# A change to a kernel

A Trainium2 kernel in raw Bass. Each change is traced through the code before it is run; then its result is given, and at the end why.

## The inputs

The reference program's inputs, by name, type and shape:

~~~text
x: float32 [6250, 256]
src: int32 [100000]
dst: int32 [100000]
edge_type_8: int32 [100000]
L0_gnn_W1: float32 [256, 128]
L0_gnn_b1: float32 [128]
L0_gnn_W2: float32 [128, 256]
L0_gnn_b2: float32 [256]
L0_ffn_router_w: float32 [8, 256]
L0_ffn_w1: float32 [8, 256, 256]
L0_ffn_b1: float32 [8, 256]
L0_ffn_w2: float32 [8, 256, 256]
L0_ffn_b2: float32 [8, 256]
L1_gnn_W: float32 [8, 256, 256]
L1_gnn_attn_src: float32 [8, 32]
L1_gnn_attn_dst: float32 [8, 32]
L1_ffn_Wr: float32 [256, 8]
L1_ffn_br: float32 [8]
L1_ffn_W1: float32 [8, 256, 512]
L1_ffn_b1: float32 [8, 512]
L1_ffn_W2: float32 [8, 512, 256]
L1_ffn_b2: float32 [8, 256]
L1_ffn_gamma: float32 [256]
L1_ffn_beta: float32 [256]
~~~

## The kernel

This version passes the check below. Parts that the changes do not touch are left out, as marked.

~~~python
from contextlib import ExitStack
import concourse.bass as bass
from concourse import mybir
ALU = mybir.AluOpType
ACT = mybir.ActivationFunctionType
F32 = mybir.dt.float32
BF16 = mybir.dt.bfloat16
I32 = mybir.dt.int32
AX = mybir.AxisListType.X
P = 128
NODES = 6250
D = 256
KD = D // P
HID = 128
EDGES = 100000
TYPES = 8
HEADS = 8
HD = D // HEADS
EXPERTS = 8
FF = 512
NT = -(-NODES // P)
NPAD = NT * P
ET = -(-EDGES // P)
STEPS = -(-(ET + NT - 1) // 16) * 16
ETP = ET + 2
SCH = -(-(STEPS + 8) // P)
PSTEPS = SCH * P
TURNS = STEPS // 16
HALVES = ETP // 8
# ... lines 30 to 33 left out
ROW = D + HEADS
GT = 7
NG = NT // GT
GH = GT * P // 2
HW = HD + 1
SBS = 16
# ... lines 40 to 46 left out
CAPACITY = float(-(-NODES * 5 // (4 * EXPERTS)))
class Count:
    def __init__(self, ctx, nc, name):
        self.sem = ctx.enter_context(nc.semaphore(name))
        self.base = 0
    def lift(self, engine):
        engine.sem_inc(self.sem, 1)
        self.base = 1
    def after(self, n):
        self.base += n
class Tally:
    def __init__(self, engine, counts, start=0):
        self.engine, self.sem, self.start, self.base, self.n = engine, counts.sem, start, counts.base, 0
    def up(self):
        self.n += 1
        return 1
    def value(self):
        return self.base + self.start + self.n
def load_registers(engine, name, row, start, count, top=None):
    regs = [engine.alloc_register(f"{name}_{engine.engine.name}_{q}") for q in range(count)]
    engine.load(regs, row[0:1, bass.ds(start, count)])
    return regs if top is None else [engine.snap(r, min_val=0, max_val=top) for r in regs]
def first_two(c, prob, iota8m, one1, one2, top1, top2, idx1, idx2, tmp, n):
    v = c.engine
    shape = [prob.shape[0], n, 8]
    def wide(x):
        return x.unsqueeze(2).to_broadcast(shape)
    def pick(src, top, idx, one):
        v.tensor_reduce(top, src, AX, ALU.max).then_inc(c.sem, c.up())
# ... lines 76 to 80 left out
        v.tensor_reduce(idx, tmp, AX, ALU.min).then_inc(c.sem, c.up())
# ... lines 82 to 88 left out
def gnn_ffn_kernel(nc, x, src, dst, typ, src_e, dst_first, dst_firsts, g_w1, g_b1, g_w2, g_b2, m_rw, m_w1, m_b1,
# ... lines 90 to 92 left out
    def sb(name, shape, dt=F32, where=ctx):
        return where.enter_context(nc.sbuf_tensor(name, shape, dt))
    def sig(name):
        return Count(ctx, nc, name)
    with ctx:
        t_gcn = [nc.dram_tensor(f"t_gcn{k}", (NPAD, HID), F32, kind="Internal").ap() for k in range(2)]
# ... lines 99 to 108 left out
        xs = xs_flat.rearrange("p (n f) -> p n f", f=D)
# ... lines 110 to 112 left out
        dloc = sb("dloc", [P, PSTEPS])
        typf = sb("typf", [P, PSTEPS])
        joined = sb("joined", [1, PSTEPS])
        through = sb("through", [1, PSTEPS])
# ... lines 117 to 119 left out
        iota = sb("iota", [P, P])
# ... lines 121 to 124 left out
        dinv = sb("dinv", [P, NT])
        bn6 = sb("bn6", [P, NT, 6])
        mean = sb("mean", [P, NT])
        rstd = sb("rstd", [P, NT])
        lntmp = sb("lntmp", [P, NT])
        stage = sb("stage", [P, 32], I32)
        psum = ctx.enter_context(nc.psum_tensor("psum", [P, 8, 512], F32))
        ps = [psum[:, b, :] for b in range(8)]
# ... lines 133 to 137 left out
        s_pe = sig("s_pe")
        s_row = [sig(f"s_row{j}") for j in range(RB * SBS)]
        s_stage = sig("s_stage")
        s_used = sig("s_used")
        s_hot = sig("s_hot")
        s_added = sig("s_added")
        s_ld = [sig(f"s_ld{j}") for j in range(4)]
        s_same = sig("s_same")
        s_a, s_b, s_c, s_d, s_e, s_f = (sig(f"s_{k}") for k in "abcdef")
        with nc.Block() as b:
            @b.vector
            def _(v):
                for s in (s_pool, s_dve, s_act, s_pe, s_stage, s_used, s_hot, s_added, s_a, s_b, s_c, s_d, s_e, s_f):
                    s.lift(v)
        gcn_rows = ctx.enter_context(ExitStack())
        idx1 = sb("idx1", [P, ETP], I32, gcn_rows)
# ... lines 154 to 157 left out
        w1 = sb("w1", [P, KD, HID], F32, gcn_rows)
        b1 = sb("b1", [P, HID], F32, gcn_rows)
        b2 = sb("b2", [P, D], F32, gcn_rows)
        firsts_i = sb("firsts_i", [P, -(-ETP // P)], I32, gcn_rows)
        def build_hot(v, buf, start, ramp, n=8):
            return v.tensor_tensor(buf, dloc[:, bass.ds(start, n)].unsqueeze(2).to_broadcast([P, n, P]),
                                   ramp.unsqueeze(1).to_broadcast([P, n, P]), ALU.is_equal)
        with ExitStack() as ph:
            acc = big[:, 0:NT * HID].rearrange("p (n f) -> p n f", f=HID)
            wide_acc = big[:, 0:(NT + GROUP - 1) * HID].rearrange("p (n f) -> p n f", f=HID)
            hot_at = (NT + GROUP - 1) * HID
            hot = [big[:, hot_at + k * 8 * P:hot_at + (k + 1) * 8 * P].rearrange("p (s e) -> p s e", e=P) for k in range(2)]
            xn, xnt = ([big[:, hot_at + k * D:hot_at + (k + 1) * D] for k in range(m, m + 4)] for m in (0, 4))
            kcmp = big[:, hot_at:hot_at + SCH * ETP].rearrange("p (c e) -> p c e", e=ETP)
            GW = GT * P
            FT = -(-ETP // P)
# ... lines 174 to 184 stand in the diff
                step_i = sb("step_i", [P, SCH], I32, dg)
                nid_i = sb("nid_i", [P, NT], I32, dg)
# ... lines 187 to 193 stand in the diff
                n128 = sb("n128", [P, SCH], F32, dg)
                raw = [[sb(f"raw{k}_{c}", [P, P], I32, dg) for c in range(SCH)] for k in range(3)]
                rowf = [[sb(f"rowf{k}_{c}", [P, P], F32, dg) for c in range(2)] for k in range(6)]
                same = sb("same", [P, SCH, LINK], F32, dg)
# ... lines 198 to 203 stand in the diff
                zeros_b = sb("zeros_b", [1, P], BF16, dg)
                tile_of = sb("tile_of", [P, NT], I32, dg)
                rows = sb("rows", [P, NT, P], I32, dg)
                below = sb("below", [P, 2, NT + 1], F32, dg)
                prev = sb("prev", [P, 2, P], F32, dg)
                @b.sync
                def _(sp):
# ... lines 211 to 213 left out
                    for g in range(NG):
                        sp.dma_start(xs[:, g * GT:(g + 1) * GT, :], xr[:, g * GT:(g + 1) * GT, :]).then_inc(s_got[g].sem, 16)
                    sp.dma_start(idx1[:], src_e).then_inc(s_ld[0].sem, 16)
                    sp.dma_start(w1[:], g_w1.rearrange("(k p) f -> p k f", p=P)).then_inc(s_in.sem, 16)
                    sp.dma_start(gw2[:], g_w2).then_inc(s_in.sem, 16)
                    sp.dma_start(b1[:], g_b1.to_broadcast([P, HID])).then_inc(s_in.sem, 16)
                    sp.dma_start(b2[:], g_b2.to_broadcast([P, D])).then_inc(s_in.sem, 16)
# ... lines 221 to 224 left out
                    for g in range(NG):
                        n = slice(g * GT, (g + 1) * GT)
                        sp.wait_ge(s_wide.sem, s_wide.base + g + 1)
                        sp.dma_start(rows_of[:, n, :], acc[:, n, :]).then_inc(s_out.sem, 16)
# ... lines 229 to 233 left out
                def _(g):
                    g.iota(iota_i[:], [[1, P]], base=0, channel_multiplier=0).then_inc(s_pool.sem, 1)
                    g.iota(pcol_i[:], [[0, 1]], base=0, channel_multiplier=1).then_inc(s_pool.sem, 1)
                    g.iota(nodes_i, [[1, GW]], base=0, channel_multiplier=0).then_inc(s_pool.sem, 1)
                    g.iota(tile_i, [[1, ETP]], base=0, channel_multiplier=0).then_inc(s_pool.sem, 1)
                    g.iota(step_i[:], [[P, SCH]], base=0, channel_multiplier=1).then_inc(s_pool.sem, 1)
                    g.iota(nid_i[:], [[P, NT]], base=0, channel_multiplier=1).then_inc(s_pool.sem, 1)
                    def last_rows(p):
                        g.wait_ge(s_tile.sem, s_tile.base + 2 * p + 2)
                        for n in range(p * GT, (p + 1) * GT):
                            g.indirect_dma_start(out=rows[:, n, :], out_offset=None, in_=dst,
                                                 in_offset=bass.IndirectOffsetOnAxis(ap=tile_of[:, n:n + 1], axis=0)
                                                 ).then_inc(s_rows[p].sem, 16)
# ... lines 247 to 256 left out
                def _(v):
                    c = Tally(v, s_dve)
                    def begin(p):
                        for f in range(FT):
                            i = p * FT + f
                            if i >= 4:
                                v.wait_ge(s_counted.sem, s_counted.base + i - 3)
                            v.tensor_scalar(began[i % 4][:], nodes, first[:, f:f + 1], None, ALU.is_ge).then_inc(s_a.sem, 1)
                        v.wait_ge(s_a.sem, s_a.base + p * FT + FT)
                        v.tensor_scalar(first[:], first[:], -float(GW), None, ALU.add).then_inc(s_stage.sem, 1)
                        v.wait_ge(s_stage.sem, s_stage.base + p + 2)
# ... lines 268 to 274 stand in the diff
                        v.wait_ge(s_row[k].sem, s_row[k].base + 48)
                        if k >= 2:
                            v.wait_ge(s_act.sem, s_act.base + k - 1)
                        r, q = [raw[m][k][:] for m in range(3)], [rowf[m][k % 2][:] for m in range(6)]
# ... lines 279 to 284 left out
                        v.scalar_tensor_tensor(q[4], q[0], float(P - 1), q[4], ALU.is_le, ALU.mult).then_inc(c.sem, c.up())
                        v.wait_ge(c.sem, c.value())
                        v.scalar_tensor_tensor(q[5], q[1], 1.0, q[4], ALU.add, ALU.mult).then_inc(c.sem, c.up())
                        v.wait_ge(c.sem, c.value())
                        v.scalar_tensor_tensor(near[:, k, :], q[0], 1.0, q[4], ALU.add, ALU.mult).then_inc(c.sem, c.up())
                        v.tensor_tensor(same[:, k, 1:P], q[5][:, 1:P], q[5][:, 0:P - 1], ALU.is_equal).then_inc(c.sem, c.up())
# ... lines 291 to 296 stand in the diff
                    v.tensor_copy(iota[:], iota_i[:]).then_inc(c.sem, c.up())
                    v.tensor_copy(pcol[:], pcol_i[:]).then_inc(c.sem, c.up())
                    v.tensor_copy(stepf[:], step_i[:]).then_inc(c.sem, c.up())
                    v.tensor_copy(nid[:], nid_i[:]).then_inc(c.sem, c.up())
                    v.memset(ones[:], 1.0).then_inc(c.sem, c.up())
                    v.memset(ones_b[:], 1.0).then_inc(c.sem, c.up())
                    v.memset(zeros_b[:], 0.0).then_inc(c.sem, c.up())
                    v.memset(same[:, :, 0:1], 1.0).then_inc(s_c.sem, 1)
                    v.memset(same[:, :, P:LINK], 1.0).then_inc(s_c.sem, 1)
                    v.memset(below[:, :, 0:1], 0.0).then_inc(c.sem, c.up())
# ... lines 307 to 310 left out
                    v.tensor_scalar(ident[:], iota[:], pcol[:, 0:1], None, ALU.is_equal).then_inc(c.sem, c.up())
                    v.tensor_scalar(iota8m[:], iota[:, 0:8], -8.0, None, ALU.add).then_inc(c.sem, c.up())
                    v.tensor_scalar(minus_p[:], pcol[:], -1.0, -1.0, ALU.mult, ALU.add).then_inc(s_c.sem, 1)
                    v.tensor_scalar(first_i, first_i, float(NT - 1), None, ALU.min).then_inc(c.sem, c.up())
# ... lines 315 to 323 left out
                    begin(0)
                    v.wait_ge(s_pe.sem, s_pe.base + 1)
                    v.tensor_copy(kall[:, 0:392], ps[0][:, 0:392]).then_inc(c.sem, c.up())
                    v.tensor_copy(kall[:, 392:ETP], ps[1][:, 0:ETP - 392]).then_inc(c.sem, c.up())
# ... lines 328 to 334 stand in the diff
                    v.tensor_tensor(nf[:], stepf[:], tf[:], ALU.subtract).then_inc(c.sem, c.up())
                    v.tensor_copy(ti[:], tf[:]).then_inc(c.sem, c.up())
# ... lines 337 to 347 stand in the diff
                            v.bn_stats(bn6[:, n, :], xs[:, n, :]).then_inc(c.sem, c.up())
                    v.wait_ge(c.sem, c.value())
                    me, mo, ve, vo = (bn6[:, :, k] for k in (1, 4, 2, 5))
                    v.tensor_tensor(mean[:], me, mo, ALU.add).then_inc(c.sem, c.up())
                    v.tensor_tensor(lntmp[:], me, mo, ALU.subtract).then_inc(c.sem, c.up())
                    v.tensor_tensor(rstd[:], ve, vo, ALU.add).then_inc(c.sem, c.up())
                    v.wait_ge(c.sem, c.value())
                    v.tensor_scalar(mean[:], mean[:], 0.5, None, ALU.mult).then_inc(c.sem, c.up())
                    v.tensor_tensor(lntmp[:], lntmp[:], lntmp[:], ALU.mult).then_inc(c.sem, c.up())
                    v.wait_ge(c.sem, c.value())
                    v.scalar_tensor_tensor(rstd[:], lntmp[:], D / 4.0, rstd[:], ALU.mult, ALU.add).then_inc(c.sem, c.up())
                    v.wait_ge(c.sem, c.value())
                    v.tensor_scalar(rstd[:], rstd[:], 1.0 / D, EPS, ALU.mult, ALU.add).then_inc(s_norm.sem, 1)
# ... lines 361 to 374 stand in the diff
                        "p (h s) -> p h s", s=8)[:, :, 0]).then_inc(c.sem, c.up())
                    v.memset(big[:, NT * HID:(NT + GROUP - 1) * HID], 0.0).then_inc(c.sem, c.up())
                    v.wait_ge(s_act.sem, s_act.base + SCH)
                    v.tensor_scalar(past[:], slot[:], 911.0, None, ALU.mult).then_inc(c.sem, c.up())
# ... lines 379 to 381 left out
                    v.wait_ge(c.sem, c.value())
                    v.tensor_scalar(past[:], past[:], 16, None, ALU.arith_shift_right).then_inc(c.sem, c.up())
                    v.wait_ge(c.sem, c.value())
                    v.scalar_tensor_tensor(slot[:], past[:], -float(RING), slot[:], ALU.mult, ALU.add).then_inc(c.sem, c.up())
# ... lines 386 to 425 stand in the diff
                        t.wait_ge(s_d.sem, s_d.base + k + 1)
                        if k >= 1:
                            t.wait_ge(s_act.sem, s_act.base + k)
                        for m in range(2):
# ... lines 430 to 434 left out
                    def turn(n):
                        t.wait_ge(s_used.sem, s_used.base + n + 1)
                        if n >= 2:
                            t.wait_ge(s_added.sem, s_added.base + n - 1)
                        for k in range(KD):
                            m = t.transpose(ps[n % 2][:, k * P:(k + 1) * P], xn[n % 4][:, k * P:(k + 1) * P], ident[:])
# ... lines 441 to 458 stand in the diff
                        if n < NT and n % GT == 0:
                            turn_tables(n // GT)
                        if n < NT:
# ... lines 462 to 467 stand in the diff
                    m.then_inc(s_deg.sem, 1)
                @b.scalar
                def _(a):
                    def keep_tables(k):
                        a.wait_ge(s_pe.sem, s_pe.base + k + 2)
                        w = slice(k * P, (k + 1) * P)
                        for m, o in enumerate((dloc, typf)):
                            a.copy(o[:, w], ps[2][:, m * P:(m + 1) * P]).then_inc(s_b.sem, 1)
                        for m, o in enumerate((onward, through)):
                            a.copy(o[:, w], ps[2][0:1, (m + 2) * P:(m + 3) * P]).then_inc(s_b.sem, 1)
                        a.copy(slot[:, w], ps[3][0:1, 2 * P:3 * P]).then_inc(s_b.sem, 1)
                        a.copy(idx3[:, w], ps[3][:, 0:P]).then_inc(s_b.sem, 1)
                        a.copy(nrow[:, w], ps[3][0:1, P:2 * P]).then_inc(s_b.sem, 1)
                        a.wait_ge(s_b.sem, s_b.base + 7 * (k + 1))
# ... lines 482 to 500 stand in the diff
                    a.activation(deg[:], deg[:], ACT.Sqrt).then_inc(s_deg.sem, 1)
            s_ld[0].after(16)
            s_ld[2].after(16)
            s_ld[3].after(16)
# ... lines 505 to 511 left out
            s_tile.after(2 * NG)
# ... lines 513 to 516 left out
            s_same.after(32)
            s_out.after(16 * NG)
            s_wide.after(NG)
            for k in range(SCH):
                s_row[k].after(48)
# ... lines 522 to 528 stand in the diff
            for conv in range(2):
                with nc.Block() as b, ExitStack() as cv:
                    ring = sb(f"ring{conv}", [P, RING, HID], F32, cv)
                    def sums(q):
                        bank = 2 * (q % 2)
                        return psum[:, bank:bank + 2, :].rearrange("p b (r f) -> p (b r) f", f=HID)
                    @b.gpsimd
                    def _(g):
                        freed_to = g.alloc_register(f"freed{conv}")
                        freed_at = g.alloc_register(f"freed_at{conv}")
                        for p in range(HALVES):
                            if p >= HALF_RING:
                                g.load([freed_to], freed[0:1, p:p + 1])
                                g.reg_alu(freed_at, freed_to, 0, ALU.max)
                                g.wait_ge(s_used.sem, s_used.base + g.snap(freed_at, min_val=0, max_val=STEPS))
# ... lines 544 to 549 left out
                    def _(sp):
                        for p in range(HALVES):
                            sp.wait_ge(s_row[p % HALF_RING].sem, s_row[p % HALF_RING].base + 128 * (p // HALF_RING + 1))
                            sp.sem_inc(s_c.sem, 1)
                    def ended_by(q):
                        return 0 if q < HALVES else min(GROUP * q + GROUP - ETP + 1, NT)
                    if conv == 0:
                        @b.scalar
                        def _(a):
# ... lines 559 to 562 left out
                            for q in range(HALVES, 2 * TURNS):
                                n = slice(ended_by(q - 1), ended_by(q))
                                a.wait_ge(s_d.sem, s_d.base + q - HALVES + 1)
                                a.dma_start(rows_of[:, n, :], acc[:, n, :]).then_inc(s_out.sem, 16)
                            a.wait_ge(s_out.sem, s_out.base + 16 * (2 * TURNS - HALVES))
                    @b.tensor
                    def _(t):
# ... lines 570 to 573 left out
                        for q in range(2 * TURNS):
# ... lines 575 to 581 left out
                            if q >= 2:
                                t.wait_ge(s_added.sem, s_added.base + q - 1)
                            for i in range(2):
                                t.matmul(ps[2 * (q % 2) + i][:], zero_row[0:1, 0:P], zero_row[:], start=True, stop=False, skip_group_check=True)
                            t.wait_ge(s_hot.sem, s_hot.base + q + 1)
                            t.wait_ge(s_c.sem, s_c.base + landed + 1)
                            for j in range(8):
                                m = t.matmul(sums(q)[:, to[j], :], hot[q % 2][:, j, :], ring[:, at[j], :],
                                             start=False, stop=j == 7, skip_group_check=True)
                            m.then_inc(s_used.sem, 8)
                    @b.vector
                    def _(v):
                        first_of = v.alloc_register(f"first{conv}")
                        build_hot(v, hot[0][:], 0, ps[7][:, 0:P]).then_inc(s_hot.sem, 1)
                        for q in range(2 * TURNS):
                            if q + 1 < 2 * TURNS:
                                if q:
                                    v.wait_ge(s_used.sem, s_used.base + q * 8)
                                build_hot(v, hot[1 - q % 2][:], q * 8 + 8, ps[7][:, 0:P]).then_inc(s_hot.sem, 1)
                            if conv == 0 and q == 2:
                                v.tensor_tensor(xs[:], xs[:], b2[:].unsqueeze(1).to_broadcast([P, NT, D]), ALU.add).then_inc(s_dve.sem, 1)
# ... lines 603 to 605 left out
                            v.wait_ge(s_used.sem, s_used.base + q * 8 + 8)
                            if q:
                                v.wait_ge(s_added.sem, s_added.base + q)
                            v.tensor_tensor(nodes_at, nodes_at, sums(q), ALU.add).then_inc(s_added.sem, 1)
                            if conv == 0 and q >= HALVES:
                                n = slice(ended_by(q - 1), ended_by(q))
                                wide = [P, n.stop - n.start, HID]
                                dv = dinv[:, n].unsqueeze(2).to_broadcast(wide)
                                v.wait_ge(s_added.sem, s_added.base + q + 1)
                                v.tensor_tensor(acc[:, n, :], acc[:, n, :], dv, ALU.mult).then_inc(s_a.sem, 1)
                                v.wait_ge(s_a.sem, s_a.base + q - HALVES + 1)
                                v.tensor_tensor(acc[:, n, :], acc[:, n, :], b1[:].unsqueeze(1).to_broadcast(wide), ALU.add).then_inc(s_b.sem, 1)
                                v.wait_ge(s_b.sem, s_b.base + q - HALVES + 1)
                                v.scalar_tensor_tensor(acc[:, n, :], acc[:, n, :], 0.0, dv, ALU.max, ALU.mult).then_inc(s_d.sem, 1)
# ... lines 620 to 622 left out
                s_used.after(STEPS)
                s_added.after(2 * TURNS)
                s_hot.after(2 * TURNS)
# ... lines 626 to 633 left out
        with ExitStack() as mo:
# ... lines 635 to 640 left out
            with ExitStack() as ex:
                w1 = sb("m_w1s", [P, EXPERTS, KD, D], F32, ex)
# ... lines 643 to 647 left out
                with ExitStack() as ph:
# ... lines 649 to 656 left out
                    xa = [sb(f"m_xa{k}", [P, HID], F32, ph) for k in range(4)]
                    xat = [sb(f"m_xat{k}", [P, P], F32, ph) for k in range(4)]
                    xn = [sb(f"m_xn{k}", [P, GT, D], F32, ph) for k in range(2)]
                    xnt = [sb(f"m_xnt{k}", [P, D], F32, ph) for k in range(4)]
# ... lines 661 to 677 left out
                    s_var, s_sqrt, s_norm, s_flip, s_flat, s_logit, s_took, s_exp = (
                        sig(f"s_r_{k}") for k in ("var", "sqrt", "norm", "flip", "flat", "logit", "took", "exp"))
                    s_sel, s_rank, s_addr, s_sent, s_count, s_end, s_pad, s_nth = (
                        sig(f"s_r_{k}") for k in ("sel", "rank", "addr", "sent", "count", "end", "pad", "nth"))
                    vector_steps = []
                    with nc.Block() as b:
                        @b.sync
                        def _(sp):
                            sp.dma_start(rw[:], m_rw.rearrange("(k p) e -> p k e", p=P)).then_inc(s_in.sem, 16)
                            sp.dma_start(b1c[:], m_b1.rearrange("p e k -> p (e k)")).then_inc(s_in.sem, 16)
                            sp.dma_start(w1[:], m_w1.rearrange("e (k p) f -> p e k f", p=P)).then_inc(s_out.sem, 16)
                            sp.dma_start(w2[:], m_w2.rearrange("e (k p) f -> p e k f", p=P)).then_inc(s_out.sem, 16)
                            sp.dma_start(b2r.rearrange("p e f -> p (e f)"),
                                         m_b2.rearrange("e f -> (e f)").unsqueeze(0).to_broadcast([P, EXPERTS * D])).then_inc(s_out.sem, 16)
# ... lines 692 to 695 left out
                            sp.dma_start(b1r.rearrange("p e f -> p (e f)"), t_b1.to_broadcast([P, EXPERTS * D])).then_inc(s_out.sem, 16)
                            for g in range(NG):
# ... lines 698 to 700 left out
                                sp.sem_inc(s_sent.sem, 1)
# ... lines 702 to 705 left out
                        def _(g_):
                            g_.iota(nth_i[:], [[1, SLOTS]], base=0, channel_multiplier=0).then_inc(s_nth.sem, 1)
                            g_.wait_ge(s_nth.sem, s_nth.base + 1)
                            for g in range(NG):
                                g_.wait_ge(s_addr.sem, s_addr.base + g + 1)
                                for j in range(GT):
                                    n = g * GT + j
                                    for k in range(2):
                                        q = g % 2 * 2 * GT + 2 * j + k
                                        g_.indirect_dma_start(out=t_tok, out_offset=bass.IndirectOffsetOnAxis(ap=addr[:, k, n:n + 1], axis=0),
                                                              in_=xn[g % 2][:, j, :], in_offset=None).then_inc(s_row[q].sem, 16)
# ... lines 717 to 721 left out
                        def _(a):
                            def scaled(n):
                                if n >= 4:
                                    a.wait_ge(s_turned.sem, s_turned.base + n - 3)
                                a.activation(xa[n % 4][:], acc[:, n, :], ACT.Copy, scale=dinv[:, n:n + 1]).then_inc(s_scaled.sem, 1)
                            def first_half(g):
                                for j in range(GT):
# ... lines 729 to 734 left out
                                    a.copy(xat[n % 4][:], ps[n % 2][:, 0:P]).then_inc(s_evened.sem, 1)
                            def spread(g):
                                a.wait_ge(s_var.sem, s_var.base + g + 1)
                                r = rstd[:, g * GT:(g + 1) * GT]
# ... lines 739 to 743 left out
                            for g in range(NG):
                                if g + 1 < NG:
                                    first_half(g + 1)
                                for j in range(GT):
# ... lines 748 to 751 left out
                                    a.copy(xnt[n % 4][:], ps[4 + n % 2][:, 0:D]).then_inc(s_flat.sem, 1)
# ... lines 753 to 757 left out
                        def _(t):
# ... lines 759 to 774 left out
                            def flip(n):
                                t.wait_ge(s_norm.sem, s_norm.base + n + 1)
# ... lines 777 to 807 left out
                        def _(v):
                            c = Tally(v, s_dve)
                            v.tensor_scalar(upper[:], iota[:], minus_p[:, 0:1], 0.0, ALU.add, ALU.is_ge).then_inc(s_const.sem, 1)
# ... lines 811 to 957 left out
                with ExitStack() as ph:
# ... lines 959 to 978 left out
                    with nc.Block() as b:
# ... lines 980 to 1012 left out
                            def up(i):
                                batch(t, up_of, 1, i)
                                t.wait_ge(s_flat.sem, s_flat.base + i + 1)
                                if i >= 2:
                                    t.wait_ge(s_biased.sem, s_biased.base + i - 1)
                                e = t.snap(up_of[i % 8], min_val=0, max_val=EXPERTS - 1)
                                for k in range(KD):
                                    m = t.matmul(ps[2 + i % 2][:, 0:D], xt[i % 3][:, k * P:(k + 1) * P], w1[:, e, k, :],
                                                 start=(k == 0), stop=(k == KD - 1))
                                m.then_inc(s_up.sem, 1)
# ... lines 1023 to 1065 left out
                        def _(v):
# ... lines 1067 to 1069 left out
                            def bias(i):
# ... lines 1071 to 1138 left out
            with ExitStack() as ph:
# ... lines 1140 to 1143 left out
                xn = [sb(f"a_xn{k}", [P, D], F32, ph) for k in range(3)]
                xnt = [sb(f"a_xnt{k}", [P, D], F32, ph) for k in range(2)]
                rows = [sb(f"a_rows{k}", [P, TYPES, HEADS, HW], F32, ph) for k in range(2)]
                s_comb, s_eps, s_seen, s_spread, s_inv, s_norm = (sig(f"s_p_{k}") for k in ("comb", "eps", "seen", "spread", "inv", "norm"))
                s_turned, s_flat, s_wide, s_left, s_right, s_attn = (
# ... lines 1149 to 1273 left out
            acc = big[:].rearrange("p (n w) -> p n w", w=ROW)
            with ExitStack() as ph:
# ... lines 1276 to 1334 left out
                with nc.Block() as b:
# ... lines 1336 to 1346 left out
                    def _(sp):
# ... lines 1348 to 1351 left out
                        def nodes(n):
# ... lines 1353 to 1367 left out
                    def _(a):
# ... lines 1369 to 1393 left out
                        for k in range(-1, NSB + 1):
# ... lines 1395 to 1406 left out
                                a.wait_ge(s_cross.sem, cross(k, "rows"))
# ... lines 1408 to 1413 left out
                            if 0 <= k < NSB:
                                a.wait_ge(s_chain.sem, chain(k, "fall"))
                                a.activation(fade[:], fade[:], ACT.Exp,
                                             scale=joined[0:1, k * SBS:k * SBS + 1]).then_inc(s_fade.sem, 1)
# ... lines 1418 to 1499 left out
                    def _(v):
# ... lines 1501 to 1567 left out
                        def weigh(q):
                            n, h = divmod(q, 2)
                            v.wait_ge(s_soft.sem, s_soft.base + 2 * n + 1)
                            rows = ring[:, slots(n, h), :, 0:HD]
# ... lines 1572 to 1634 left out
        with ExitStack() as ph:
            FC = FF // P
            tt = [sb("f_tt", [P, NPAD], F32, ph), big[:, 0:NPAD]]
            w1 = [sb(f"f_w1s{k}", [P, KD, FF], F32, ph) for k in range(2)]
# ... lines 1639 to 1655 left out
            LAST = NODES - (NT - 1) * P
# ... lines 1657 to 1659 left out
            with ExitStack() as nz, nc.Block() as b:
                recip = sb("f_recip", [P, NT, HEADS], F32, nz)
                xn = [sb(f"f_xn{k}", [P, D], F32, nz) for k in range(4)]
# ... lines 1663 to 1726 left out
                def _(a):
# ... lines 1728 to 1730 left out
                    def normalise(n):
# ... lines 1732 to 1734 left out
                        a.activation(xn[n % 4][:], xs[:, n, :], ACT.Identity, bias=shift[:, n:n + 1],
                                     scale=rstd[:, n:n + 1]).then_inc(s_xn.sem, 1)
# ... lines 1737 to 1749 left out
                def _(t):
# ... lines 1751 to 1757 left out
                    def feature_sums(n):
                        rows = P if n < NT - 1 else LAST
# ... lines 1760 to 1860 left out
            with nc.Block() as b:
# ... lines 1862 to 1881 left out
                def _(a):
                    with a.Fori(0, NG) as i:
                        for e in range(2):
                            for u in range(UE):
# ... lines 1886 to 1889 left out
                                a.activation(hid[0][:, f, q * GH:(q + 1) * GH], ps[u % 4][:, 0:GH], ACT.Gelu,
                                             bias=b1[e][:, f:f + 1]).then_inc(s_act.sem, 1)
# ... lines 1892 to 2001 left out
~~~

## The check

Each version is built for the chip and then run in the instruction-level simulator with its race detector on. The run must end, and the outputs must be finite and agree with the reference within bounds. A version can fail by a data race, a semaphore race, a deadlock, NaN or inf, wrong values, a read of memory that it has not written, or a refusal by the build. The simulator fills memory that was never written with NaN and refuses most reads of bytes that still belong to an earlier tile.

## Change 1, to the kernel above

~~~diff
--- before.py
+++ after.py
@@ -174,11 +174,12 @@
             tile_i = past[:, 0:ETP]
             first_i = nrow[:, 0:ETP]
             nodes_i = idx3[:, 0:GW]
-            nodes = dloc[:, 0:GW]
             s_rows = s_row[SCH:SCH + NG]
             s_counted, s_tile, s_norm, s_deg, s_wide = s_row[37:42]
             s_got = [s_ld[1]] + s_row[42:48]
             vector_steps = []
+            EARLY = 3
+            late = {3 + GT * (p - EARLY): p for p in range(EARLY, NG)}
             with ExitStack() as dg, nc.Block() as b:
                 iota_i = sb("iota_i", [P, P], I32, dg)
                 pcol_i = sb("pcol_i", [P, 1], I32, dg)
@@ -187,7 +188,7 @@
                 pcol = sb("pcol", [P, 1], F32, dg)
                 stepf = sb("stepf", [P, SCH], F32, dg)
                 krow = sb("krow", [1, ETP], F32, dg)
-                kall = sb("kall", [P, ETP], F32, dg)
+                kall = dloc[:, 0:ETP]
                 tf = sb("tf", [P, SCH], F32, dg)
                 ti = sb("ti", [P, SCH], I32, dg)
                 nf = sb("nf", [P, SCH], F32, dg)
@@ -198,6 +199,8 @@
                 near = sb("near", [P, SCH, P], BF16, dg)
                 deg = sb("deg", [P, NT], F32, dg)
                 first = sb("first", [P, FT], F32, dg)
+                nodes_f = sb("nodes", [P, GW], F32, dg)
+                nodes = nodes_f[:]
                 nid = sb("nid", [P, NT], F32, dg)
                 began = [sb(f"began{k}", [P, GW], BF16, dg) for k in range(4)]
                 ones_b = sb("ones_b", [P, 1], BF16, dg)
@@ -268,7 +271,7 @@
                     def count(p):
                         w = slice(p * GT + 1, p * GT + 1 + GT)
                         v.wait_ge(s_counted.sem, s_counted.base + p * FT + FT)
-                        v.tensor_scalar(below[:, 0, w], ps[4 + p % 2][:, 0:GT], -1.0, 0.0, ALU.add, ALU.max).then_inc(s_tile.sem, 1)
+                        v.tensor_scalar(below[:, 0, w], ps[7][:, 0:GT], -1.0, 0.0, ALU.add, ALU.max).then_inc(s_tile.sem, 1)
                         v.wait_ge(s_tile.sem, s_tile.base + 2 * p + 1)
                         v.tensor_copy(tile_of[:, p * GT:(p + 1) * GT], below[:, 0, w]).then_inc(s_tile.sem, 1)
                     def tables(k):
@@ -291,6 +294,13 @@
                         v.scalar_tensor_tensor(q[3], r[1], float(TYPES), r[2], ALU.mult, ALU.add).then_inc(c.sem, c.up())
                         v.wait_ge(c.sem, c.value())
                         v.sem_inc(s_d.sem, 1)
+                    def last_ones(p):
+                        w = slice(p * GT, (p + 1) * GT)
+                        found = began[p % 4][:].rearrange("p (n e) -> p n e", e=P)
+                        v.wait_ge(s_rows[p].sem, s_rows[p].base + 16 * GT)
+                        v.tensor_tensor(found, rows[:, w, :], nid[:, w].unsqueeze(2).to_broadcast([P, GT, P]), ALU.is_le).then_inc(c.sem, c.up())
+                        v.wait_ge(c.sem, c.value())
+                        v.tensor_reduce(below[:, 1, p * GT + 1:p * GT + 1 + GT], found, AX, ALU.add).then_inc(c.sem, c.up())
                     v.wait_ge(s_pool.sem, s_pool.base + 6)
                     v.tensor_copy(nodes, nodes_i).then_inc(c.sem, c.up())
                     v.tensor_copy(krow[:], tile_i).then_inc(c.sem, c.up())
@@ -328,7 +338,7 @@
                     v.wait_ge(c.sem, c.value())
                     count(0)
                     for k in range(SCH):
-                        v.tensor_scalar(kcmp[:, k, :], kall[:], stepf[:, k:k + 1], None, ALU.is_le).then_inc(c.sem, c.up())
+                        v.tensor_scalar(kcmp[:, k, :], kall, stepf[:, k:k + 1], None, ALU.is_le).then_inc(c.sem, c.up())
                     v.wait_ge(c.sem, c.value())
                     v.tensor_reduce(tf[:], kcmp[:, :, 1:ETP], AX, ALU.add).then_inc(c.sem, c.up())
                     v.wait_ge(c.sem, c.value())
@@ -337,11 +347,9 @@
                     v.wait_ge(c.sem, c.value())
                     v.tensor_scalar(n128[:], nf[:], -float(P), None, ALU.mult).then_inc(s_c.sem, 1)
                     v.wait_ge(s_c.sem, s_c.base + 4)
-                    for p in range(1, NG):
+                    for p in range(1, EARLY):
                         begin(p)
-                        if p >= 2:
-                            count(p - 1)
-                    count(NG - 1)
+                        count(p)
                     for g in range(NG):
                         v.wait_ge(s_got[g].sem, s_got[g].base + 16)
                         for n in range(g * GT, (g + 1) * GT):
@@ -361,14 +369,36 @@
                     v.wait_ge(s_norm.sem, s_norm.base + 2)
                     v.reciprocal(rstd[:], rstd[:]).then_inc(c.sem, c.up())
                     v.wait_ge(c.sem, c.value())
-                    v.scalar_tensor_tensor(lntmp[:], mean[:], -1.0, rstd[:], ALU.mult, ALU.mult).then_inc(s_norm.sem, 1)
-                    for n in range(NT + 2):
-                        if n < NT and n % GT == 0:
+                    for n in range(NT):
+                        if n % GT == 0:
                             tables(n // GT)
-                        if n >= 2:
-                            m = n - 2
-                            v.wait_ge(s_f.sem, s_f.base + m + 1)
-                            v.tensor_copy(acc[:, m, :], ps[4 + m % 4][:, 0:HID]).then_inc(s_e.sem, 1)
+                        if n >= 4:
+                            v.wait_ge(s_hot.sem, s_hot.base + n - 3)
+                        v.tensor_scalar(xn[n % 4], xs[:, n, :], mean[:, n:n + 1], rstd[:, n:n + 1],
+                                        ALU.subtract, ALU.mult).then_inc(s_used.sem, 1)
+                        if n in late:
+                            begin(late[n])
+                        if n - 2 in late:
+                            count(late[n - 2])
+                        if n >= NT - 3 * NG + 1 and (NT - 1 - n) % 3 == 0:
+                            last_ones((n - NT + 3 * NG - 1) // 3)
+                    v.wait_ge(c.sem, c.value())
+                    v.sem_inc(s_deg.sem, 1)
+                    v.wait_ge(s_deg.sem, s_deg.base + 2)
+                    v.tensor_tensor(below[:, :, 1:NT + 1], below[:, :, 1:NT + 1],
+                                    ps[2][:, 0:2 * NT].rearrange("p (k n) -> p k n", k=2), ALU.subtract).then_inc(c.sem, c.up())
+                    v.wait_ge(c.sem, c.value())
+                    v.scalar_tensor_tensor(deg[:], below[:, 0, 1:NT + 1], float(P), below[:, 1, 1:NT + 1], ALU.mult, ALU.add).then_inc(c.sem, c.up())
+                    v.wait_ge(c.sem, c.value())
+                    v.tensor_scalar(deg[:], deg[:], 1.0, None, ALU.add).then_inc(s_deg.sem, 1)
+                    v.wait_ge(s_deg.sem, s_deg.base + 4)
+                    v.reciprocal(dinv[:], deg[:]).then_inc(c.sem, c.up())
+                    v.tensor_tensor(ps[7][:, 0:P], iota[:], iota[:], ALU.max).then_inc(c.sem, c.up())
+                    v.wait_ge(c.sem, c.value())
+                    v.wait_ge(s_e.sem, s_e.base + NT)
+                    for g in range(NG):
+                        n = slice(g * GT, (g + 1) * GT)
+                        v.tensor_tensor(acc[:, n, :], acc[:, n, :], dinv[:, n].unsqueeze(2).to_broadcast([P, GT, HID]), ALU.mult).then_inc(s_wide.sem, 1)
                     v.memset(zero_row[:], 0.0).then_inc(c.sem, c.up())
                     v.memset(freed[:, 0:HALF_RING - 1], 0).then_inc(c.sem, c.up())
                     v.tensor_copy(freed[:, HALF_RING - 1:HALVES], krow[:, 0:(HALVES - HALF_RING + 1) * 8].rearrange(
@@ -386,40 +416,19 @@
                     v.wait_ge(c.sem, c.value())
                     v.tensor_tensor(past[:].rearrange("p (q s) -> p q s", s=GROUP), by_group,
                                     by_group[:, :, 0:1].to_broadcast([1, PSTEPS // GROUP, GROUP]), ALU.subtract).then_inc(c.sem, c.up())
-                    for p in range(NG):
-                        w = slice(p * GT, (p + 1) * GT)
-                        found = began[p % 4][:].rearrange("p (n e) -> p n e", e=P)
-                        v.wait_ge(s_rows[p].sem, s_rows[p].base + 16 * GT)
-                        v.tensor_tensor(found, rows[:, w, :], nid[:, w].unsqueeze(2).to_broadcast([P, GT, P]), ALU.is_le).then_inc(c.sem, c.up())
-                        v.wait_ge(c.sem, c.value())
-                        v.tensor_reduce(below[:, 1, p * GT + 1:p * GT + 1 + GT], found, AX, ALU.add).then_inc(c.sem, c.up())
-                    v.wait_ge(c.sem, c.value())
-                    v.sem_inc(s_deg.sem, 1)
-                    v.wait_ge(s_deg.sem, s_deg.base + 2)
-                    v.tensor_tensor(below[:, :, 1:NT + 1], below[:, :, 1:NT + 1],
-                                    ps[2][:, 0:2 * NT].rearrange("p (k n) -> p k n", k=2), ALU.subtract).then_inc(c.sem, c.up())
-                    v.wait_ge(c.sem, c.value())
-                    v.scalar_tensor_tensor(deg[:], below[:, 0, 1:NT + 1], float(P), below[:, 1, 1:NT + 1], ALU.mult, ALU.add).then_inc(c.sem, c.up())
-                    v.wait_ge(c.sem, c.value())
-                    v.tensor_scalar(deg[:], deg[:], 1.0, None, ALU.add).then_inc(s_deg.sem, 1)
-                    v.wait_ge(s_deg.sem, s_deg.base + 4)
-                    v.reciprocal(dinv[:], deg[:]).then_inc(c.sem, c.up())
-                    v.tensor_tensor(ps[7][:, 0:P], iota[:], iota[:], ALU.max).then_inc(c.sem, c.up())
-                    v.wait_ge(c.sem, c.value())
-                    v.wait_ge(s_e.sem, s_e.base + NT)
-                    for g in range(NG):
-                        n = slice(g * GT, (g + 1) * GT)
-                        v.tensor_tensor(acc[:, n, :], acc[:, n, :], dinv[:, n].unsqueeze(2).to_broadcast([P, GT, HID]), ALU.mult).then_inc(s_wide.sem, 1)
+                    v.wait_ge(c.sem, c.value())
                     vector_steps.append(c.n)
                 @b.tensor
                 def _(t):
                     def tiles_begun(p):
-                        t.matmul(ps[4 + p % 2][:, 0:GT], zeros_b[0:1, :], zeros_b[0:1, 0:GT], start=True, stop=False, skip_group_check=True)
+                        if p >= 1:
+                            t.wait_ge(s_tile.sem, s_tile.base + 2 * (p - 1) + 1)
+                        t.matmul(ps[7][:, 0:GT], zeros_b[0:1, :], zeros_b[0:1, 0:GT], start=True, stop=False, skip_group_check=True)
                         for f in range(FT):
                             i = p * FT + f
                             t.wait_ge(s_a.sem, s_a.base + i + 1)
                             for j in range(GT):
-                                m = t.matmul(ps[4 + p % 2][:, j:j + 1], began[i % 4][:, j * P:(j + 1) * P], ones_b[:],
+                                m = t.matmul(ps[7][:, j:j + 1], began[i % 4][:, j * P:(j + 1) * P], ones_b[:],
                                              start=False, stop=f == FT - 1, skip_group_check=True)
                             m.then_inc(s_counted.sem, 1)
                     def turn_tables(k):
@@ -441,18 +450,16 @@
                         m.then_inc(s_hot.sem, 1)
                     def project(n):
                         t.wait_ge(s_added.sem, s_added.base + n + 1)
-                        if n >= 4:
-                            t.wait_ge(s_e.sem, s_e.base + n - 3)
+                        if n >= 3:
+                            t.wait_ge(s_e.sem, s_e.base + n - 2)
                         for k in range(KD):
-                            m = t.matmul(ps[4 + n % 4][:, 0:HID], xnt[n % 4][:, k * P:(k + 1) * P], w1[:, k, :],
+                            m = t.matmul(ps[4 + n % 3][:, 0:HID], xnt[n % 4][:, k * P:(k + 1) * P], w1[:, k, :],
                                          start=(k == 0), stop=(k == KD - 1))
                         m.then_inc(s_f.sem, 1)
                     t.wait_ge(s_dve.sem, s_dve.base + vector_steps[0])
                     t.matmul(ps[0][:, 0:392], ones[0:1, :], krow[0:1, 0:392], start=True, stop=True)
                     t.matmul(ps[1][:, 0:ETP - 392], ones[0:1, :], krow[0:1, 392:ETP], start=True, stop=True).then_inc(s_pe.sem, 1)
-                    for p in range(NG):
-                        if p >= 2:
-                            t.wait_ge(s_tile.sem, s_tile.base + 2 * (p - 2) + 1)
+                    for p in range(EARLY):
                         tiles_begun(p)
                     t.wait_ge(s_in.sem, s_in.base + 64)
                     for n in range(NT + 2):
@@ -462,6 +469,8 @@
                             turn(n)
                         if n >= 2:
                             project(n - 2)
+                        if n in late:
+                            tiles_begun(late[n])
                     t.wait_ge(s_deg.sem, s_deg.base + 1)
                     for k, lo in ((0, 1), (1, 0)):
                         m = t.matmul(ps[2][:, 0:2 * NT], prev[:, k, :], below[:, :, lo:lo + NT], start=(k == 0), stop=(k == 1))
@@ -482,19 +491,15 @@
                         a.sem_inc(s_act.sem, 1)
                     a.wait_ge(s_norm.sem, s_norm.base + 1)
                     a.activation(rstd[:], rstd[:], ACT.Sqrt).then_inc(s_norm.sem, 1)
-                    a.wait_ge(s_norm.sem, s_norm.base + 3)
-                    for n in range(NT + 1):
+                    for n in range(NT + 2):
                         if n < NT:
+                            a.wait_ge(s_hot.sem, s_hot.base + n + 1)
                             if n >= 4:
-                                a.wait_ge(s_hot.sem, s_hot.base + n - 3)
-                            a.activation(xn[n % 4], xs[:, n, :], ACT.Identity, bias=lntmp[:, n:n + 1],
-                                         scale=rstd[:, n:n + 1]).then_inc(s_used.sem, 1)
-                        if n >= 1:
-                            m = n - 1
-                            a.wait_ge(s_hot.sem, s_hot.base + m + 1)
-                            if m >= 4:
-                                a.wait_ge(s_f.sem, s_f.base + m - 3)
-                            a.copy(xnt[m % 4], ps[m % 2][:, 0:D]).then_inc(s_added.sem, 1)
+                                a.wait_ge(s_f.sem, s_f.base + n - 3)
+                            a.copy(xnt[n % 4], ps[n % 2][:, 0:D]).then_inc(s_added.sem, 1)
+                        if n >= 2:
+                            a.wait_ge(s_f.sem, s_f.base + n - 1)
+                            a.copy(acc[:, n - 2, :], ps[4 + (n - 2) % 3][:, 0:HID]).then_inc(s_e.sem, 1)
                         if n % GT == 2:
                             keep_tables(n // GT)
                     a.wait_ge(s_deg.sem, s_deg.base + 3)
@@ -522,7 +527,7 @@
             for g in range(NG):
                 s_got[g].after(16)
                 s_rows[g].after(16 * GT)
-            s_norm.after(3)
+            s_norm.after(2)
             s_deg.after(4)
             for k in (s_used, s_hot, s_added, s_f, s_e):
                 k.after(NT)
~~~

### Trace

1. The hunks in order.
 - H1 drops `nodes = dloc[:, 0:GW]`; adds `EARLY`, `late`.
 - H2 turns `kall` into `dloc[:, 0:ETP]`.
 - H3 adds SBUF `nodes_f`.
 - H4 moves `count` to PSUM bank 7.
 - H5 adds `last_ones` (began, rows, below, s_rows).
 - H6 drops a `[:]`.
 - H7 runs only begin/count 1 and 2 before the norm statistics.
 - H8 makes Vector write `xn`, interleaves late begin/count/last_ones, and moves the degree block ahead of the `freed`/`past` work.
 - H9 removes the old degree block, adds a final c wait, and puts `tiles_begun` on bank 7 with an s_tile wait.
 - H10 puts `project` on banks 4 to 6.
 - H11 adds late `tiles_begun`.
 - H12 makes Scalar copy `xnt` and `acc`.
 - H13 sets `s_norm.after(2)`.

2. Constants: NT=49, ETP=784, SCH=7, NG=GT=7, FT=7, GW=896. `late` = {3:3, 10:4, 17:5, 24:6}.

3. Does `kall` in dloc meet `keep_tables`, which writes dloc? Vector fills kall from banks 0 and 1, waits on c, reads it into kcmp, and waits on c again. `keep_tables(0)` needs `s_pe.base + 2`, from `turn_tables(0)`, which needs `s_d.base + 1`, raised inside `tables(0)`, later on Vector. The reads finish first. `nodes`, now read until n=24, has its own 3584 bytes, written by `tensor_copy(nodes, nodes_i)`. That copy and the constants before begin(0) are followed by left-out lines 315-323, which already had to order the same copy. Net growth is 3584-3136 = 448 bytes per partition, so no sum is formed. The source `nodes_i` in idx3 is still read only at the start.

4. Bank 7. Before its start matmul, `tiles_begun(p)` waits for `s_tile.base + 2*(p-1) + 1`. Count 0 raises 1 and 2, count 1 raises 3 and 4, count 2 raises 5 and 6. For p=1 the wait is 1, the PSUM read of count 0; for p=3 it is 5; for p=6 it is 11, count 5. Vector reads after `s_counted` reaches 7(p+1), so PE and Vector never overlap on the bank. The first matmul has start=True and clears the bank's bits, as the Trainium skill's PSUM page describes; it writes zeros to 7 columns and the others accumulate. No other group opens on bank 7. The final iota write to `ps[7]` comes after count(6) at n=26.

5. Early phase, hang or not? begin(0) at f=4 needs s_counted 1, supplied by tiles_begun(0). begin(1), i=11, needs 8, so tiles_begun(1) must pass its s_tile wait of 1; count(0) is already done. begin(2), i=18, needs 15, behind s_tile 3 from count(1), also done.

6. Late phase at n=3. Vector issues xn 3 (s_used 4), then begin(3), i=21..27. i=24 needs s_counted 21, present. i=25 needs 22, so PE must reach tiles_begun(3), after turn(3) and project(1). turn(3) wants s_used 4 and s_added 2; project(1) wants s_added 2. Scalar produces those at n=0 and n=1 from s_hot 1 and 2. Nothing there depends on Vector beyond n=3. count(3) follows at Vector n=5. At n=10, i=32 needs 29; turn(10) and project(8) need s_added 9, obtainable, and s_tile 7 came at n=5. The trip at n=24 has the same distances, and count(6) is at n=26.

7. xn and xnt rings. Vector at n waits s_hot n-3, so transpose n-4 has finished reading `xn[n % 4]`. Scalar waits s_f n-3, so project n-4 has finished with `xnt[n % 4]`. turn(n) waits s_added n-1, so bank n%2 has been copied for n-2. Vector's new operands `mean` and `rstd` are fp32 [P,1] columns; both lie behind the c wait after reciprocal. The formula (x-mean)*rstd equals the old scale and bias. xn overlays kcmp, whose reduce was waited for.

8. Banks 4 to 6. project(n) waits s_e n-2, so acc copies through n-3 are complete; bank 4+n%3 was last used by n-3. Scalar at n waits s_f n-1 and copies n-2. Last trips: n=49 copies 47, n=50 copies 48; s_e ends at 49. project(48) wants s_e 46, from Scalar n=47, which needs project(45) and, by order, nothing later than turn(48). No cycle.

9. Tables. tables(k) run at n=7k and keep_tables(k) at Scalar n=7k+2, for k=0..6. turn_tables(k) wants s_act k, given at n=7k-5. tables(k) wants s_act k-1. Both lie in the past.

10. `last_ones`: n≥29 with (48-n)%3==0 gives n=30,33,...,48 and p=0..6. `found` reuses began[p%4]; count(6) at n=26 saw all 49 s_counted, so PE has finished reading. Slot 0 again at p=4: the reduce of p=0 was covered by the c wait inside last_ones(1). rows are gathered after s_tile 2p+2, and s_rows[p] is awaited in full at 112, the full multiple the DMA page asks for.

11. Removed ordering: the s_act SCH wait formerly preceded `sem_inc(s_deg)`, and PE then wrote `ps[2]`, which keep_tables reads. Can PE now collide with Scalar on bank 2? keep_tables(6) runs at Scalar n=44 and ends behind its wait on s_b 49. project(48) waits s_e 46, raised by a Scalar copy at n=47, issued after that wait. The degree matmuls follow project(48), so the order holds by another path. `past`/`slot` work still has its own s_act wait.

12. Degree block. last_ones ends in c increments awaited before s_deg 1. PE reads below and raises 2, Vector updates below and raises 3, Scalar raises 4. `deg` has c waits between its steps. dinv is awaited on c, s_e reaches 49, then acc is multiplied and s_wide released. zero_row, freed and past touch no acc; the final c wait drains them. s_norm now totals 1 from Vector plus 1 from Sqrt = 2, matching `after(2)`.

13. Does Pool's queue permit late counts? `last_rows(6)` now waits until Vector n=26, while tables(0) needs s_row[0] at 48. If the raw gathers stood behind all last_rows calls, tables(0) would hang. Lines 247-256, which hold the calls, are left out, so their order cannot be settled; no printed line shows such an order.

14. Weighing: every printed ring, bank and semaphore count closes. The riskiest new access is the degree matmul into bank 2 without the explicit s_act wait, closed by `t.wait_ge(s_e.sem, s_e.base + n - 2)` in project(48). The unseen Pool order leaves some risk of a hang. The forecast is a pass.

Verdict before the run: it passes the check (chance of passing: 82 in 100).

### Result

The version passed the check. It also gave the right result on a Trainium2 chip.

## Why change 1 passed

A near version failed with a data race:

~~~text
RaceCondition: Single-core race (core 0)
WRITE(dloc) without proper synchronization with prior op READ(dloc) which is DVE instruction #139, but this WRITE is only synchronized with DVE instructions through #134.
Prior Instruction I-548 : DVE TensorScalarPtr wait:S[s_row37]>=21 out=[dt.bfloat16@began0_set:[[896, 128], [1, 896]]] in=[dt.float32@dloc_set:[[896, 128], [1, 896]], dt.float32@first_set+3:[[7, 128], [1, 1]]] op0=AluOpType.is_ge reverse0=False op1=AluOpType.bypass reverse1=False apply_transpose=False is_tensor_scalar_addr=False is_scalar_tensor_tensor=False is_tensor_tensor_scan=False negate_second_output=False  update:S[s_a]++1
[cut]
~~~

From that version to this one:

~~~diff
--- before.py
+++ after.py
@@ -175,5 +175,4 @@
             first_i = nrow[:, 0:ETP]
             nodes_i = idx3[:, 0:GW]
-            nodes = dloc[:, 0:GW]
             s_rows = s_row[SCH:SCH + NG]
             s_counted, s_tile, s_norm, s_deg, s_wide = s_row[37:42]
@@ -190,5 +189,5 @@
                 stepf = sb("stepf", [P, SCH], F32, dg)
                 krow = sb("krow", [1, ETP], F32, dg)
-                kall = sb("kall", [P, ETP], F32, dg)
+                kall = dloc[:, 0:ETP]
                 tf = sb("tf", [P, SCH], F32, dg)
                 ti = sb("ti", [P, SCH], I32, dg)
@@ -201,4 +200,6 @@
                 deg = sb("deg", [P, NT], F32, dg)
                 first = sb("first", [P, FT], F32, dg)
+                nodes_f = sb("nodes", [P, GW], F32, dg)
+                nodes = nodes_f[:]
                 nid = sb("nid", [P, NT], F32, dg)
                 began = [sb(f"began{k}", [P, GW], BF16, dg) for k in range(4)]
@@ -338,5 +339,5 @@
                     count(0)
                     for k in range(SCH):
-                        v.tensor_scalar(kcmp[:, k, :], kall[:], stepf[:, k:k + 1], None, ALU.is_le).then_inc(c.sem, c.up())
+                        v.tensor_scalar(kcmp[:, k, :], kall, stepf[:, k:k + 1], None, ALU.is_le).then_inc(c.sem, c.up())
                     v.wait_ge(c.sem, c.value())
                     v.tensor_reduce(tf[:], kcmp[:, :, 1:ETP], AX, ALU.add).then_inc(c.sem, c.up())
~~~

The place most easily broken is `nodes`. Vector now runs `begin(3)` to `begin(6)` at n = 3, 10, 17 and 24, while Scalar runs `keep_tables(0)` from its n = 2 and writes `dloc` through `a.copy(o[:, w], ...)`. Seven 128-column copies cover all 896 columns of `dloc[:, 0:GW]`.

The near version kept `nodes` there. Its message names a Vector read of `dloc` with `s_row37` >= 21, output `began0` and scalar `first_set+3`: in `begin(p)` that is i = 24, p = 3, f = 3. The writer is cut off; it is likely a `keep_tables` copy, ordered only through DVE #134 while the read is #139.

This version gives the ramp its own bytes, `nodes_f = sb("nodes", [P, GW], F32, dg)`, and lends `dloc` to `kall` instead. `kall` is last read into `kcmp`, behind `v.wait_ge(c.sem, c.value())`, before `tables(0)` raises `s_d`. Tensor needs that increment for `turn_tables(0)`, and Scalar needs the resulting `s_pe.base + 2` before it writes `dloc`. In the kernel before the change, every `begin` preceded `tables(0)`, which protected the shared buffer.

The deciding rule, from the message and the Trainium skill's architecture overview: engines run independently, so a read and a later overwrite on another engine need a semaphore path.

The trace in hindsight. The forecast was right. Step 3 decided it: `kall` is finished before `keep_tables(0)`, and `nodes`, "now read until n=24", has its own 3584 bytes. It did not spell out that a late `begin` would race in `dloc`, and step 14 ranked the bank 2 matmul as the riskiest access instead. Step 3 leaned on left-out lines for the ordering of the first `nodes` copy, and step 13 left the Pool order open; the simulator pass settles both for the simulator, and the right result on a chip shows no hang in that run.

To carry over. When loop trips are moved later so that they interleave with another phase, list every buffer those trips read and check whether another engine reuses it in that phase; a scratch alias that was safe under the old order should hold only data whose last read precedes the first overwrite by a semaphore path.
